# A change to a kernel

A Trainium2 kernel in raw Bass. Each change is traced through the code before it is run; then its result is given, and at the end why.

## The inputs

The reference program's inputs, by name, type and shape:

~~~text
L0_attn_hidden_states: float32 [2, 1024, 256]
L0_attn_Wqkv_w: float32 [4096, 256]
L0_attn_Wqkv_b: float32 [4096]
L0_attn_lambda_q1: float32 [128]
L0_attn_lambda_k1: float32 [128]
L0_attn_lambda_q2: float32 [128]
L0_attn_lambda_k2: float32 [128]
L0_attn_subln_w: float32 [256]
L0_attn_out_w: float32 [256, 2048]
L0_attn_out_b: float32 [256]
L0_ffn_W1: float32 [1024, 256]
L0_ffn_W2: float32 [256, 1024]
L0_ffn_W3: float32 [1024, 256]
L1_attn_Wq: float32 [256, 256]
L1_attn_bq: float32 [256]
L1_attn_Wk: float32 [256, 256]
L1_attn_bk: float32 [256]
L1_attn_Wv: float32 [256, 256]
L1_attn_bv: float32 [256]
L1_attn_Wo: float32 [256, 256]
L1_attn_bo: float32 [256]
L1_ffn_w12: float32 [8, 256, 256]
L1_ffn_w3: float32 [8, 256, 128]
L1_ffn_router_w: float32 [8, 256]
L1_ffn_expert_bias: float32 [8]
L1_ffn_sw1: float32 [1024, 256]
L1_ffn_sw2: float32 [1024, 256]
L1_ffn_sw3: float32 [256, 1024]
~~~

## The kernel

This version passes the check below. Parts that the changes do not touch are left out, as marked.

~~~python
from contextlib import ExitStack
import numpy as np
import concourse.bass as bass
from concourse import mybir
F32 = mybir.dt.float32
F32R = mybir.dt.float32r
BF16 = mybir.dt.bfloat16
ACT = mybir.ActivationFunctionType
ALU = mybir.AluOpType
AX = mybir.AxisListType
P = 128
B, T, HID = 2, 1024, 256
NT = T // P
KC = HID // P
# ... lines 15 to 40 left out
def program(nc, d, ctx):
    def sem(name):
        return ctx.enter_context(nc.semaphore(name))
    def sb(name, shape, dt=F32, scope=ctx):
        return scope.enter_context(nc.sbuf_tensor(name, shape, dt))
# ... lines 46 to 56 left out
    eps_col = sb("eps_col", [P, 1])
# ... lines 58 to 68 left out
    mv = sb("mv", [P, NT, 2])
    sd = sb("sd", [P, NT])
# ... lines 71 to 80 left out
        w2b = sb("w2b", [P, CH_F0, HID], F32, s)
        w2_h = sb("w2_h", [P, CH_F0, HID], F32R, s)
        w2_l = sb("w2_l", [P, CH_F0, HID], F32R, s)
    with ExitStack() as s:
        O = sb("O", [P, NT, 4, E0], F32, s)
        ssq = sb("ssq", [P, 2 * STEPS0], F32, s)
        orms = sb("orms", [P, 2, STEPS0], F32, s)
        orstd = sb("orstd", [P, STEPS0], F32, s)
        K_h = sb("K_h", [P, 2, T], F32R, s)
        K_l = sb("K_l", [P, 2, T], F32R, s)
        Q_h = sb("Q_h", [P, 2, 2, T], F32R, s)
        Q_l = sb("Q_l", [P, 2, 2, T], F32R, s)
        V_h = sb("V_h", [P, NT, E0], F32R, s)
        V_l = sb("V_l", [P, NT, E0], F32R, s)
        E1 = [sb(f"E1_{i}", [P, T], F32, s) for i in range(2)]
        E2 = [sb(f"E2_{i}", [P, T], F32, s) for i in range(2)]
        PT_h = [sb(f"PT_h{i}", [P, T], F32R, s) for i in range(2)]
        PT_l = [sb(f"PT_l{i}", [P, T], F32R, s) for i in range(2)]
        nmax = sb("nmax", [P, 4, 2], F32, s)
        lsum = sb("lsum", [P, 4, 2], F32, s)
        rsum = sb("rsum", [P, 8, 2], F32, s)
        mixc = sb("mixc", [P, 4], F32, s)
        sq_junk = sb("sq_junk", [P, E0], F32, s)
        Wo_raw = sb("Wo_raw", [P, 4, HID], F32, s)
        Wo_h = sb("Wo_h", [P, 4, HID], F32R, s)
        Wo_l = sb("Wo_l", [P, 4, HID], F32R, s)
        On = [sb(f"On{i}", [P, 2, E0], F32, s) for i in range(2)]
        OT_h = [sb(f"OT_h{i}", [P, 4, P], F32R, s) for i in range(2)]
        OT_l = [sb(f"OT_l{i}", [P, 4, P], F32R, s) for i in range(2)]
    s = ctx
    Vs = sb("Vs", [P, NT, 4, 32], F32, s)
    QS = sb("QS", [P, 4, T], F32R, s)
    nmax1_cols = sb("nmax1_cols", [P, NT, P], F32R, s)
# ... lines 114 to 119 stand in the diff
    Wb_raw = sb("Wb_raw", [P, KC, 4 * P], F32, s)
    Wb_h = sb("Wb_h", [P, KC, 4 * P], F32R, s)
    Wb_l = sb("Wb_l", [P, KC, 4 * P], F32R, s)
    with ExitStack() as s:
        silu_g = [sb(f"silu_g{i}", [P, HALF], F32, s) for i in range(2)]
        comb_bc = sb("comb_bc", [P, EXPERTS, NT, P], F32, s)
# ... lines 126 to 134 stand in the diff
        ta = sb("ta", [P, NT, EXPERTS], F32, s)
        tb = sb("tb", [P, NT, EXPERTS], F32, s)
        comb_oh = sb("comb_oh", [P, 2, NT, EXPERTS], F32, s)
        comb, oh = comb_oh[:, 0], comb_oh[:, 1]
        tm = sb("tm", [P, NT], F32, s)
        combT = sb("combT", [NT * EXPERTS, P], F32, s)
        Xn = sb("Xn", [P, NT, HID], F32, s)
    with ExitStack() as s:
        bb = sb("bb", [P, 4], F32, s)
        alibi = sb("alibi", [P, 2, T], F32, s)
        V1 = sb("V1", [P, NT, HID], F32, s)
        st_k = sb("st_k", [P, HALF], F32, s)
        st_q = sb("st_q", [P, HALF], F32, s)
        neg_k = sb("neg_k", [P, HALF], F32R, s)
        neg_q = sb("neg_q", [P, HALF], F32R, s)
        KS = sb("KS", [P, 2, T], F32R, s)
        PT = sb("PT", [P, PIECES1, HALF], F32, s)
        nmax1 = sb("nmax1", [P, NT], F32, s)
        nmax1_part = sb("nmax1_part", [P, 2, NT // 2], F32, s)
        rsum1 = sb("rsum1", [P, NT], F32, s)
        OTs = sb("OTs", [P, T], F32, s)
        O1 = sb("O1", [P, NT, HID], F32, s)
        O1T_h, O1T_l = QS[:, 0:KC], QS[:, KC:2 * KC]
    const_in = sem("const_in")
    w2_in = sem("w2_in")
    x_in = sem("x_in")
    out_done = sem("out_done")
    wa_in = sem("wa_in")
    ba_in = sem("ba_in")
    wo_in = sem("wo_in")
    w2_out = sem("w2_out")
    fw_in = [sem("fw_in0"), sem("fw_in1")]
    wb_in = sem("wb_in")
    wv_in = sem("wv_in")
    rw_in = sem("rw_in")
# ... lines 170 to 178 left out
    ln_ag = sem("ln_ag")
    ln_sd = sem("ln_sd")
# ... lines 181 to 232 left out
    rw_hi = sem("rw_hi")
# ... lines 234 to 280 left out
    def tile(i, n=P):
        return slice(i * n, (i + 1) * n)
# ... lines 283 to 332 left out
    LN_B = 4 * NT
# ... lines 334 to 338 left out
    def _(sp):
# ... lines 340 to 348 left out
            sp.dma_start(alibi[:], d["alibi"][g]).then_inc(bb_in, 16)
        def load_chunk(b, c, j, down):
            cc = b * CHUNKS + c
            sp.wait_ge(fw_lo, cc + 1)
            sp.dma_start(Fw_raw[j % 2][:, 0:2 * KC * P], d["fa"][c]).then_inc(fw_in[j % 2], 16)
            sp.dma_start(Fw_raw[j % 2][:, 2 * KC * P:], down).then_inc(fw_in[j % 2], 16)
        def load_x(b):
            sp.dma_start(Xn[:], d["x"][b].rearrange("(t p) n -> p t n", p=P)).then_inc(x_in, 16)
        sp.dma_start(w2a[:], d["w2"]).then_inc(w2_in, 16)
        sp.dma_start(hada_raw[:], d["hada"]).then_inc(w2_in, 16)
        load_x(0)
        for t, src in ((ident, "ident"), (mask_raw, "mask"), (bsel, "bsel"), (isum, "isum"),
                       (subln, "subln")):
            sp.dma_start(t[:], d[src]).then_inc(const_in, 16)
        for t, src in ((rows_bc, "rows"), (lam_in, "lam"), (rbias, "rbias"), (first, "first")):
            sp.dma_start(t[:], d[src].partition_broadcast(P)).then_inc(const_in, 16)
        load_wa(0)
        load_ba(0)
        sp.wait_ge(w2_ready, 4)
        sp.dma_start(d["w2s"].rearrange("c p n -> p c n"), w2b[:]).then_inc(w2_out, 16)
        sp.wait_ge(w2_out, 16)
        with sp.Fori(0, B) as b:
            with sp.Fori(0, GROUPS0) as g:
                it = b * GROUPS0 + g
                sp.wait_ge(wa_lo, 4 * it + 4)
                load_wa(g + 1)
                sp.wait_ge(pj_dve, it * UNITS_IT + UNITS_IT)
                sp.nop(nofuse=True)
                sp.wait_ge(wo_lo, it + 1)
                sp.dma_start(Wo_raw[:], d["wo0"][g]).then_inc(wo_in, 16)
                load_ba(g + 1)
            with sp.Fori(0, CH_F0 // QUAD) as q:
                sp.wait_ge(pv_done, GROUPS0 * STEPS0 * (b + 1))
# ... lines 382 to 387 stand in the diff
            with sp.Fori(0, GROUPS1 - 1) as g:
                it = b * GROUPS1 + g
                sp.wait_ge(wb_lo, it + 1)
                load_wb(g + 1)
                sp.wait_ge(uk_full, 4 * it + 4)
                sp.wait_ge(uq_full, 4 * it + 4)
                load_bb(g + 1)
# ... lines 395 to 401 stand in the diff
                    sp.wait_ge(ct_copy, b + 1)
                    sp.dma_start(d["combs"], combT[:]).then_inc(combt_out, 16)
                    sp.wait_ge(combt_out, 16 * b + 16)
                    for e in range(EXPERTS):
                        src = d["combs"].rearrange("(t e) p -> e t p", e=EXPERTS)[e]
                        sp.dma_start(comb_bc[:, e], src.partition_broadcast(P)).then_inc(comb_in, 16)
                load_chunk(b, CH_F0 + c, c, d["fb"][c])
            with sp.Fori(0, CH_ROUTED // QUAD) as q:
                for j in range(QUAD):
                    e = q * QUAD + j
                    load_chunk(b, CH_F0 + CH_SHARED + e, j, d["fb"][CH_SHARED + e])
            sp.wait_ge(ln_done, LN_B * b + LN_B)
            sp.dma_start(d["out"][b].rearrange("(t p) n -> p t n", p=P), X[:]).then_inc(out_done, 16)
# ... lines 415 to 422 stand in the diff
                    pe.wait_ge(gu_used, 2 * CHUNKS * b + 2)
                else:
                    pe.wait_ge(ln_done, LN_B * b + NT * (k - 1) + 2 * j + 2)
                for c in range(KC):
                    for r in range(2):
                        mm = nc.tensor.transpose(xt_bank[j][:, c * 2 * P + r * P:c * 2 * P + (r + 1) * P],
                                                 (X if k else Xn)[:, 2 * j + r, tile(c)], ident[:])
                mm.then_inc(xt_ps, 1)
        def wait_xt(b, k, h=1):
            pe.wait_ge(xt_lo, LN_B // 2 * b + 4 * k + 2 * h + 2)
        def project0(it, u):
            if u == 0:
                pe.wait_ge(wa_lo, 4 * it + 4)
            if u < UNITS0:
                if u >= 4:
                    pe.wait_ge(pj_dve, UNITS_IT * it + u - 3)
                w, n = tile(u // 2), tile(u % 2, HALF)
                for c in range(KC):
                    mm = pass3(pe, ring[u % 4], Wa_h[:, c, w], Wa_l[:, c, w], XT_h[:, c, n], XT_l[:, c, n],
                               c == 0, c == KC - 1)
            else:
                t, w = u - UNITS0, slice(UNITS0 // 2 * P, PROJ0)
                if t >= 2:
                    pe.wait_ge(pj_dve, UNITS_IT * it + u - 1)
                for c in range(KC):
                    mm = pass3(pe, v_bank(t), XT_h[:, c, tile(t)], XT_l[:, c, tile(t)],
                               Wa_h[:, c, w], Wa_l[:, c, w], c == 0, c == KC - 1)
            mm.then_inc(pj_mm, 1)
        def out_transpose(it, t, alone=False):
            pe.wait_ge(on_done, NT * it + t + 1)
            if t >= (2 if alone else 1):
                pe.wait_ge(ot_lo, NT * it + t - (1 if alone else 0))
            for c in range(4):
# ... lines 456 to 509 left out
                    mm = nc.tensor.transpose(ps[2][:, tile(kb)], E1[n % 2][:, tile(kb)], ident[:])
                mm.then_inc(pt_ps, 1)
            for s in range(STEPS0):
                if s >= 2:
                    transpose_p(s - 2)
                if s != NT:
                    scores(s)
                for t in v_tiles(s):
                    project0(it, UNITS0 + t)
                project_out(s, 0)
                if s >= 3:
                    weigh_values(s - 3)
                if s == NT:
                    scores(s)
                project_out(s, 1)
            for kind, n in tail0(last):
                if kind == "u":
                    if n % 2 == 0 and n < 4:
                        pe.wait_ge(exp_done[n // 2], STEPS0 * it + STEPS0)
                    project0(it + 1, n)
                elif kind == "t":
                    transpose_p(n)
                else:
                    weigh_values(n)
        def attn0_out(b):
            it = b * GROUPS0 + GROUPS0 - 1
            out_transpose(it, 0, True)
            for t in range(NT):
                if t + 1 < NT:
                    out_transpose(it, t + 1, True)
                if t >= 2:
                    pe.wait_ge(z_done, LN_B * b + t - 1)
                out_product(it, t)
        def gate_up(b, c, j, layer=None):
# ... lines 544 to 551 stand in the diff
                        w, n = tile(k * KC + kc), tile(h, HALF)
                        mm = pass3(pe, ps[2 + h][:, tile(k, HALF)], Fw_h[j][:, w], Fw_l[j][:, w],
                                   XT_h[:, kc, n], XT_l[:, kc, n], kc == 0, kc == KC - 1)
                    mm.then_inc(ready, 1)
        def down(b, c, j):
            cc = b * CHUNKS + c
            w = slice(2 * KC * P, FFN_COLS)
            for t in range(NT):
                if t % 4 == 0:
                    pe.wait_ge(h_lo, 2 * cc + t // 4 + 5)
                mm = pass3(pe, ring[t // 2][:, tile(t % 2, HID)], H_h[j % 2][:, tile(t)], H_l[j % 2][:, tile(t)],
                           Fw_h[j][:, w], Fw_l[j][:, w], False, True, skip_group_check=True)
                if t in (1, 3, 5):
                    mm.then_inc(y_bank, 1)
            mm.then_inc(down_mm, 1)
        def ffn(b, layer, c0, chunks):
            def body(q, last):
                for j in range(QUAD):
                    c = q * QUAD + (c0 + j)
                    if not (last and j == QUAD - 1):
                        gate_up(b, c + 1, (j + 1) % QUAD)
                    if j == 0:
                        pe.wait_ge(y_zero, 3 * b + 2 * layer + 1)
                    down(b, c, j)
            gate_up(b, c0, 0, layer)
            if layer == 1:
                router_weights(b)
            quads(pe, chunks // QUAD, body)
        def values1(b, t):
            if t == 0:
                pe.wait_ge(wv_lo, b + 1)
                wait_xt(b, 2, 0)
            if t >= 2:
# ... lines 585 to 658 left out
                for kind, n in slot1(j, last):
                    if kind == "a":
                        score_piece(H + 1, (j + 1) % 4, n)
                    elif kind == "t":
                        score_piece_t(H, j, n)
                    elif kind in ("uk", "uq"):
                        stack1(kind, 1 if j == 0 else 0, n, it + (0 if j == 0 else 1), H - (1 if j == 2 and n == 0 else 0))
                        stacked += kind == "uk"
                    elif kind == "n":
                        if stacked:
                            pe.wait_ge(uq_full, pieces + 2 - n)
                        pe.wait_ge(n_done, 2 * H + 2 - n)
                        max_rows(H + 1 - n, n)
                    elif kind == "v":
                        weigh_values(H, j, n)
                    elif kind == "o":
                        output(H - 1, pieces + stacked)
                    elif kind == "end":
                        output(H, pieces + (0 if last else 2))
        def attn1_out(b):
            pe.wait_ge(o1_done, HEADS1 * b + HEADS1 + 1)
            for j in range(NT // 2):
                for c in range(KC):
                    for r in range(2):
                        mm = nc.tensor.transpose(xt_bank[j][:, c * 2 * P + r * P:c * 2 * P + (r + 1) * P],
                                                 O1[:, 2 * j + r, tile(c)], ident[:])
                mm.then_inc(o1t_ps, 1)
            for t in range(NT):
                pe.wait_ge(o1t_lo, 4 * b + t // 2 + 1)
                for c in range(KC):
                    mm = pass3(pe, ring[t // 2][:, tile(t % 2, HID)], O1T_h[:, c, tile(t)], O1T_l[:, c, tile(t)],
                               Wv_h[:, 1, c, :], Wv_l[:, 1, c, :], c == 0, c == KC - 1)
                mm.then_inc(y1_mm, 1)
# ... lines 692 to 697 stand in the diff
                    mm = pass3(pe, ps[0][:, n], Rw_h[:, c, :], Rw_l[:, c, :], XT_h[:, c, n], XT_l[:, c, n],
                               c == 0, c == KC - 1)
                mm.then_inc(lg_mm, 1)
            for t in range(NT):
                if t % 4 == 0:
                    pe.wait_ge(lg_copy, 2 * b + t // 4 + 1)
                mm = nc.tensor.transpose(ps[1][:, tile(t)], LG[:, tile(t)], ident[:])
            mm.then_inc(lg_t, 1)
# ... lines 706 to 712 stand in the diff
            pe.wait_ge(xt_lo, q + 1)
            nc.tensor.matmul(xt_bank[q], hada[:], w2_h[:, n, :], start=True, stop=False)
            nc.tensor.matmul(xt_bank[q], hada[:], w2_l[:, n, :], start=False, stop=True).then_inc(pre_pe, 1)
        with pe.Fori(0, B) as b:
            wait_xt(b, 0)
            for u in range(UNITS0):
                project0(b * GROUPS0, u)
            pe.wait_ge(w2_ready, 4)
            pe.wait_ge(pre_dve, 13)
            attn0_group(b, 0, False, False)
            with pe.Fori(1, GROUPS0 - 1) as g:
# ... lines 724 to 734 stand in the diff
                elif kind == "V":
                    values1(b, n)
                elif kind == "a":
                    if n == PIECES1 - 1:
                        pe.wait_ge(o_zero, b + 1)
                        pe.wait_ge(v1_done, NT * b + NT)
                    score_piece(b * HEADS1, 0, n)
                elif kind == "n":
                    pe.wait_ge(uq_full, 4 * GROUPS1 * b + 2)
                    max_rows(b * HEADS1, n)
            with pe.Fori(0, GROUPS1 - 1) as g:
# ... lines 746 to 765 stand in the diff
                q = slice(2 * D0, UNITS0 // 2 * D0)
                nc.scalar.mul(Wa_raw[:, :, q], Wa_raw[:, :, q], SCALE0).then_inc(wa_scaled, 1)
                act.wait_ge(wa_scaled, it + 1)
            part = (slice(None), i // 2, tile(i % 2, PROJ0 // 2))
            nc.scalar.copy(Wa_h[part], Wa_raw[part]).then_inc(wa_hi, 1)
        def scale_ba(it):
            act.wait_ge(ba_in, 32 * it + 32)
            nc.scalar.mul(ba[:, 2:6], ba[:, 2:6], SCALE0).then_inc(ba_scaled, 1)
            act.wait_ge(ba_scaled, it + 1)
        def take0(it, u):
            if u < UNITS0:
                act.wait_ge(pj_mm, UNITS_IT * it + u + 1)
                dst = K_h[:, u // 2, tile(u % 2, HALF)] if u < 4 else \
                    Q_h[:, (u - 4) // 4, (u - 4) // 2 % 2, tile(u % 2, HALF)]
                nc.scalar.activation(dst, ring[u % 4], ACT.Identity, bias=ba[:, u // 2:u // 2 + 1]).then_inc(pj_hi, 1)
        def out_root(it):
            act.wait_ge(or_var, it + 1)
            nc.scalar.activation(orms[:, 1], orms[:, 0], ACT.Sqrt).then_inc(or_act, 1)
        def out_high(it, t, alone=False):
            if t >= 2:
                act.wait_ge(y_mm, NT * it + t - 1)
            act.wait_ge(ot_ps, NT * it + t + 1)
            nc.scalar.copy(OT_h[t % 2][:], out_bank(t, alone).rearrange("p (c n) -> p c n", c=4)).then_inc(ot_hi, 1)
        def attn0_group(b, g, out, last):
            it = b * GROUPS0 + g
            def project_out(s, late):
                for kind, t in out0(s, late) if out else ():
                    if kind == "t":
                        out_high(it - 1, t)
            def high(n):
                w = (n % NT + 1) * P
                act.wait_ge(pt_ps, STEPS0 * it + n + 1)
                if n >= 2:
                    act.wait_ge(pv_done, STEPS0 * it + n - 1)
                nc.scalar.copy(PT_h[n % 2][:, 0:w], ps[2][:, 0:w]).then_inc(pt_hi, 1)
# ... lines 801 to 805 left out
            for s in range(STEPS0):
# ... lines 807 to 811 left out
                for m, e in ((0, E1[s % 2]), (1, E2[s % 2])):
# ... lines 813 to 815 left out
                    nc.scalar.activation(e[:, 0:w], ps[m][:, 0:w], ACT.Exp, bias=nmax[:, s % 4, m:m + 1],
                                         accum_out=lsum[:, s % 4, m:m + 1]).then_inc(exp_done[m], 1)
                for t in v_tiles(s):
                    act.wait_ge(pj_dve, UNITS_IT * it + UNITS0 + t + 1)
                    nc.scalar.copy(V_h[:, t, :], O[:, t, bass.ds(g % 2 * 2 + 1, 1), :]).then_inc(v_hi, 1)
# ... lines 821 to 829 left out
            for kind, n in tail0(last):
# ... lines 831 to 834 left out
                else:
                    if n == STEPS0 - 2:
# ... lines 837 to 839 left out
                        nc.scalar.copy(Wo_h[:], Wo_raw[:]).then_inc(wo_hi, 1)
# ... lines 841 to 849 left out
        def ffn_split(b, c, j):
            cc = b * CHUNKS + c
            act.wait_ge(fw_in[j % 2], b * (CHUNKS * 16) + (c + (2 - j % 2)) * 16)
            nc.scalar.copy(Fw_h[j][:], Fw_raw[j % 2][:]).then_inc(fw_hi, 1)
        def ffn(b, c0, chunks, routed_from):
            def body(q, last, routed=False):
                for j in range(QUAD):
# ... lines 857 to 861 left out
                    for h in range(2):
# ... lines 863 to 869 left out
                        nc.scalar.copy(H_h[j % 2][:, tile(h, HALF)], Hf[j % 2][:, tile(h, HALF)]).then_inc(h_hi, 1)
            if routed_from is None:
# ... lines 872 to 877 left out
        def split_wb(it):
            act.wait_ge(wb_in, 16 * it + 16)
            nc.scalar.copy(Wb_h[:], Wb_raw[:]).then_inc(wb_hi, 1)
        def stack1(kind, p, h, it):
            done = 4 * it + 2 * p + h
            if kind == "uq":
# ... lines 884 to 886 left out
                nc.scalar.activation(st_q[:], ps[3][:, 0:HALF], ACT.Identity, bias=bb[:, p:p + 1]).then_inc(uq_full, 1)
                act.wait_ge(uq_full, done + 1)
                nc.scalar.mul(neg_q[:], st_q[:], bsel[:, 0:1]).then_inc(uq_neg, 1)
            elif kind == "zk":
                act.wait_ge(uk_full, done + 1)
                nc.scalar.mul(neg_k[:], st_k[:], bsel[:, 1:2]).then_inc(uk_neg, 1)
        def max_rows(H, j, h):
            rows = slice(j % 2 * SLOT1 + MAX_ROW, j % 2 * SLOT1 + MAX_ROW + 2)
            act.wait_ge(nt_ps, 2 * H + h + 1)
            nc.scalar.copy(QS[rows, j, tile(h, HALF)], ps[3][rows, 0:HALF]).then_inc(n_done, 1)
        def attn1_group(b, g, last):
            it = b * GROUPS1 + g
            for j in range(4):
                H = it * 4 + j
                if j == 1 and not last:
                    act.wait_ge(u_mm, 8 * it + 8)
                    split_wb(it + 1)
                for kind, n in slot1(j, last):
                    if kind == "t":
                        kb, a, z = t_piece(n)
                        if n % 4 == 0:
                            act.wait_ge(pv1_done, 3 * H + n // 4 + 1)
                        act.wait_ge(t_ready, PIECES1 * H + n + 1)
                        nc.scalar.activation(PT[:, n, a - (z - HALF):], ps[1][:, n % 2 * HALF + a - (z - HALF):(n % 2 + 1) * HALF],
                                             ACT.Exp, scale=SCALE1).then_inc(t_used, 1)
                    elif kind == "n":
                        max_rows(H + 1 - n, (j + 1 - n) % 4, n)
                    elif kind in ("uq", "zk"):
                        stack1(kind, 1 if j == 0 else 0, n, it + (0 if j == 0 else 1))
                    elif kind == "c" and n == 0:
                        act.wait_ge(pv1_done, 3 * H + 1 + 3)
                        nc.scalar.copy(OTs[:, 0:HALF], ps[2][:, 0:HALF]).then_inc(ots_done[0], 1)
        def attn1_out(b):
            for j in range(NT // 2):
                act.wait_ge(o1t_ps, 4 * b + j + 1)
# ... lines 922 to 933 stand in the diff
        for q in range(4):
            act.wait_ge(pre_pe, q + 1)
            nc.scalar.mul(w2b[:, tile(q, 2), :], xt_bank[q].rearrange("p (c n) -> p c n", c=2),
                          float((CH_F0 * P) ** -0.5)).then_inc(w2_ready, 1)
        act.wait_ge(pre_dve, 13)
        nc.scalar.activation(lam_exp[:], lam_sum[:], ACT.Exp).then_inc(pre_act, 1)
        with act.Fori(0, B) as b:
            for u in range(UNITS0):
                take0(b * GROUPS0, u)
            attn0_group(b, 0, False, False)
            with act.Fori(1, GROUPS0 - 1) as g:
# ... lines 945 to 958 stand in the diff
                elif kind == "n":
                    max_rows(b * HEADS1, 0, n)
# ... lines 961 to 978 stand in the diff
                                        XT_h[:, :, n].bitcast(F32), ALU.subtract).then_inc(xt_lo, 1)
        def residual(b, k, t, y):
            nc.vector.tensor_tensor(X[:, t, :], y, X[:, t, :], ALU.add).then_inc(z_done, 1)
        def stats(b, k, t):
            dve.wait_ge(z_done, LN_B * b + NT * k + t + 1)
            nc.vector.bn_stats(st[:, t, :], X[:, t, :]).then_inc(ln_st, 1)
        def moments(b, k, h):
            dve.wait_ge(ln_st, LN_B * b + NT * k + 4 * h + 4)
            dve.nop(nofuse=True)
            for t in range(4 * h, 4 * h + 4):
                nc.vector.bn_aggr(mv[:, t, :], st[:, t, :]).then_inc(ln_ag, 1)
        def layernorm(b, k, h):
            n = 8 * b + 2 * k + h + 1
            dve.wait_ge(ln_sd, n)
            nc.vector.reciprocal(rstd[:, tile(h, 4)], sd[:, tile(h, 4)]).then_inc(ln_rs, 1)
            dve.wait_ge(ln_rs, n)
            for t in range(4 * h, 4 * h + 4):
                nc.vector.tensor_scalar(X[:, t, :], X[:, t, :], mv[:, t, 0:1], rstd[:, t:t + 1], ALU.subtract,
                                        ALU.mult).then_inc(ln_done, 1)
        def add_norm(b, k, wait_tile, y):
            for t in range(NT):
                wait_tile(t)
                residual(b, k, t, y(t))
                if t >= 1:
                    stats(b, k, t - 1)
                if t == 4:
                    moments(b, k, 0)
                if t == 5:
# ... lines 1007 to 1012 stand in the diff
            at = (slice(None), u // 2) if u < 4 else (slice(None), (u - 4) // 4, (u - 4) // 2 % 2)
            at += (tile(u % 2, HALF),)
            dve.wait_ge(pj_hi, UNITS0 * it + u + 1)
            nc.vector.scalar_tensor_tensor(out=l[at], in0=ring[u % 4], scalar=ba[:, u // 2:u // 2 + 1],
                                           in1=h[at].bitcast(F32), op0=ALU.add,
                                           op1=ALU.subtract).then_inc(pj_dve, 1)
        def out_mean(it, g):
            dve.wait_ge(sq_done, STEPS0 * it + STEPS0 + 1)
            nc.vector.tensor_scalar(orms[:, 0], ssq[:, bass.ds(g % 2 * STEPS0, STEPS0)], 1.0 / E0, EPS, ALU.mult,
                                    ALU.add).then_inc(or_var, 1)
        def out_rstd(it):
            dve.wait_ge(or_act, it + 1)
            nc.vector.reciprocal(orstd[:], orms[:, 1]).then_inc(or_done, 1)
            dve.wait_ge(or_done, it + 1)
        def out_normalise(it, g, t):
            if t >= 2:
                dve.wait_ge(ot_ps, NT * it + t - 1)
            for h in range(2):
                ins = nc.vector.tensor_scalar(On[t % 2][:, h:h + 1, :], O[:, t, bass.ds(g % 2 * 2 + h, 1), :],
                                              orstd[:, h * NT + t:h * NT + t + 1], None, ALU.mult)
            ins.then_inc(on_done, 1)
        def out_low(it, t, alone=False):
            dve.wait_ge(ot_hi, NT * it + t + 1)
            nc.vector.tensor_tensor(OT_l[t % 2][:], out_bank(t, alone).rearrange("p (c n) -> p c n", c=4),
                                    OT_h[t % 2][:].bitcast(F32), ALU.subtract).then_inc(ot_lo, 1)
        def attn0_group(b, g, out, last):
            it = b * GROUPS0 + g
            def project_out(s, late):
                for kind, t in out0(s, late) if out else ():
                    if kind == "t":
                        out_low(it - 1, t)
                        if 1 <= t < NT - 1:
                            out_normalise(it - 1, g + 1, t + 1)
# ... lines 1046 to 1112 left out
        def ffn(b, layer, c0, chunks, routed):
            if not routed:
                if layer == 0:
# ... lines 1116 to 1118 left out
                if layer == 1:
# ... lines 1120 to 1219 left out
                done[0] += 1
                ins.then_inc(rt_dve, 1)
                dve.wait_ge(rt_dve, R_B * b + done[0])
            def over_e(a):
                return a[:].unsqueeze(2).to_broadcast([P, NT, EXPERTS])
            def over_t(a):
                return a[:].unsqueeze(1).to_broadcast([P, NT, EXPERTS])
            def pick_first_best(vals, tmp, dst):
                then(nc.vector.tensor_reduce(tm[:], vals, AX.X, ALU.max))
                then(nc.vector.tensor_tensor(tmp, vals, over_e(tm), ALU.is_equal))
                then(nc.vector.tensor_tensor(tmp, tmp, over_t(first), ALU.mult))
                then(nc.vector.tensor_reduce(tm[:], tmp, AX.X, ALU.max))
                then(nc.vector.tensor_tensor(dst, tmp, over_e(tm), ALU.is_equal))
            then(nc.vector.tensor_scalar(ta[:], ta[:], 1.0, None, ALU.add))
            then(nc.vector.reciprocal(sc[:], ta[:]))
            then(nc.vector.tensor_tensor(sel[:], sc[:], over_t(rbias), ALU.add))
            pick_first_best(sel[:], ta[:], oh)
            then(nc.vector.scalar_tensor_tensor(out=sel[:], in0=oh, scalar=-1e30, in1=sel[:], op0=ALU.mult,
                                                op1=ALU.add))
            pick_first_best(sel[:], ta[:], tb[:])
            then(nc.vector.tensor_tensor(oh, oh, tb[:], ALU.add))
            then(nc.vector.tensor_tensor(sc[:], sc[:], oh, ALU.mult))
            then(nc.vector.tensor_reduce(tm[:], sc[:], AX.X, ALU.add))
            then(nc.vector.tensor_scalar(tm[:], tm[:], 1e-9, None, ALU.add))
            then(nc.vector.reciprocal(tm[:], tm[:]))
            then(nc.vector.tensor_tensor(comb, sc[:], over_e(tm), ALU.mult))
            assert done[0] == R_B
        dve.wait_ge(w2_in, 32)
        src, dst = w2a, w2b
        for n, h in enumerate((1, 2, 4)):
            v, o = (a[:].rearrange("p (g r h) n -> p g r (h n)", r=2, h=h) for a in (src, dst))
            nc.vector.tensor_tensor(o[:, :, 0], v[:, :, 0], v[:, :, 1], ALU.add).then_inc(pre_dve, 1)
            nc.vector.tensor_tensor(o[:, :, 1], v[:, :, 0], v[:, :, 1], ALU.subtract).then_inc(pre_dve, 1)
# ... lines 1253 to 1259 stand in the diff
        nc.vector.tensor_tensor(w2_l[:], src[:], w2_h[:].bitcast(F32), ALU.subtract).then_inc(pre_dve, 1)
        dve.wait_ge(const_in, CONSTS * 16)
        nc.vector.memset(eps_col[:], EPS).then_inc(pre_dve, 1)
        nc.vector.tensor_copy(ident_bf[:], ident[:]).then_inc(pre_dve, 1)
        nc.vector.tensor_copy(mask_bf[:], mask_raw[:]).then_inc(pre_dve, 1)
        for k in range(2):
            nc.vector.tensor_tensor_reduce(out=lam_prod[:, k, :], in0=lam_in[:, 2 * k, :], in1=lam_in[:, 2 * k + 1, :],
                                           scale=1.0, scalar=0.0, op0=ALU.mult, op1=ALU.add,
                                           accum_out=lam_sum[:, k:k + 1]).then_inc(pre_dve, 1)
        nc.vector.tensor_scalar(subln[:], subln[:], 1.0 - LAMBDA_INIT, None, ALU.mult)
        dve.wait_ge(pre_act, 1)
        nc.vector.scalar_tensor_tensor(out=neglam[:], in0=lam_exp[:, 1:2], scalar=-LAMBDA_INIT, in1=lam_exp[:, 0:1],
                                       op0=ALU.add, op1=ALU.subtract).then_inc(pre_dve, 1)
        dve.wait_ge(pre_dve, 14)
        with dve.Fori(0, B) as b:
            for u in range(UNITS0):
                take0(b * GROUPS0, u)
            dve.wait_ge(w2_out, 16)
            attn0_group(b, 0, False, False)
            with dve.Fori(1, GROUPS0 - 1) as g:
# ... lines 1280 to 1289 stand in the diff
                    stack1(kind, 0, n, b * GROUPS1)
                elif kind == "V":
                    dve.wait_ge(v1_mm, NT * b + n + 1)
                    nc.vector.tensor_tensor(V1[:, n, :], ring[2 + n % 2][:, 0:HID], rows_bc[:, 2, :],
                                            ALU.add).then_inc(v1_done, 1)
                    if n == 0:
                        nc.vector.memset(ps[2][:, 0:HALF], 0.0).then_inc(o_zero, 1)
                elif kind == "a":
                    row_max(b * HEADS1, n)
            with dve.Fori(0, GROUPS1 - 1) as g:
# ... lines 1300 to 1311 stand in the diff
            return nc.gpsimd.tensor_tensor(dst, full, high.bitcast(F32), ALU.subtract)
        def split_wa(it, i):
            pool.wait_ge(wa_hi, 4 * it + i + 1)
            part = (slice(None), i // 2, tile(i % 2, PROJ0 // 2))
            low(Wa_l[part], Wa_raw[part], Wa_h[part]).then_inc(wa_lo, 1)
        def attn0_group(b, g):
            it = b * GROUPS0 + g
            for n in range(STEPS0):
                for t in v_tiles(n):
                    pool.wait_ge(v_hi, NT * it + t + 1)
                    low(V_l[:, t, :].unsqueeze(1), O[:, t, bass.ds(g % 2 * 2 + 1, 1), :],
                        V_h[:, t, :].unsqueeze(1)).then_inc(v_lo, 1)
                w = (n % NT + 1) * P
                e1, e2 = E1[n % 2][:, 0:w], E2[n % 2][:, 0:w]
                pool.wait_ge(mix_ready, STEPS0 * it + n + 1)
                pool.nop(nofuse=True)
                nc.gpsimd.tensor_scalar(e2, e2, mixc[:, n % 4:n % 4 + 1], 1.0, ALU.mult,
                                        ALU.mult).then_inc(mix_scaled, 1)
                pool.wait_ge(mix_scaled, STEPS0 * it + n + 1)
                nc.gpsimd.tensor_tensor(e1, e1, e2, ALU.add).then_inc(p_ready, 1)
                if n in SPLIT_STEPS:
                    split_wa(it + 1, SPLIT_STEPS.index(n))
            pool.wait_ge(wo_in, 16 * it + 16)
            pool.nop(nofuse=True)
            for c in range(KC):
                w = Wo_raw[:].rearrange("p (h c) n -> p c h n", c=KC)[:, c]
                nc.gpsimd.tensor_scalar(w, w, subln[:, c:c + 1], 1.0, ALU.mult, ALU.mult).then_inc(wo_scaled, 1)
            pool.wait_ge(wo_hi, it + 1)
            low(Wo_l[:], Wo_raw[:], Wo_h[:]).then_inc(wo_lo, 1)
        def ffn_split(b, c, j):
            pool.wait_ge(fw_hi, b * CHUNKS + c + 1)
            low(Fw_l[j][:], Fw_raw[j % 2][:], Fw_h[j][:]).then_inc(fw_lo, 1)
        def attn0_out(b):
# ... lines 1345 to 1406 left out
        with pool.Fori(0, B) as b:
# ... lines 1408 to 1428 left out
            pool.wait_ge(xt_ps, LN_B // 2 * b + 12)
            add_bias(X, 1)
            ffn_split(b, CH_F0, 0)
            pool.wait_ge(rw_in, 16 * b + 16)
            pool.wait_ge(rw_hi, b + 1)
            low(Rw_l[:], Rw_raw[:], Rw_h[:]).then_inc(rw_lo, 1)
            ffn(b, CH_F0, CH_SHARED + CH_ROUTED)
def kernel(**inputs):
# ... lines 1437 to 1442 left out
    w, bias = a["L0_attn_Wqkv_w"], a["L0_attn_Wqkv_b"]
    nq, nk = 2 * HEADS0 * D0, 2 * GROUPS0 * D0
    wa, ba, bva = [], [], []
    for g in [*range(GROUPS0), 0]:
# ... lines 1447 to 1449 left out
        ba.append(np.concatenate([bias[k], bias[q]]).reshape(6, P).T)
        bva.append(bias[v])
# ... lines 1452 to 1487 left out
    rw = np.zeros((P, KC, P), f32)
    rw[:, :, 0:EXPERTS] = rows(a["L1_ffn_router_w"])
# ... lines 1490 to 1492 left out
    arrays = {
# ... lines 1494 to 1500 left out
        "fa": np.stack(fa), "fb": fb, "rw": rw, "rbias": a["L1_ffn_expert_bias"],
# ... lines 1502 to 1518 left out
~~~

## The check

Each version is built for the chip and then run in the instruction-level simulator with its race detector on. The run must end, and the outputs must be finite and agree with the reference within bounds. A version can fail by a data race, a semaphore race, a deadlock, NaN or inf, wrong values, a read of memory that it has not written, or a refusal by the build. The simulator fills memory that was never written with NaN and refuses most reads of bytes that still belong to an earlier tile.

## Change 1, to the kernel above

~~~diff
--- before.py
+++ after.py
@@ -114,6 +114,9 @@
     Wv_raw = sb("Wv_raw", [P, 2, KC, HID], F32, s)
     Wv_h = sb("Wv_h", [P, 2, KC, HID], F32R, s)
     Wv_l = sb("Wv_l", [P, 2, KC, HID], F32R, s)
+    Rw_raw = sb("Rw_raw", [P, KC, P], F32, s)
+    Rw_h = sb("Rw_h", [P, KC, P], F32R, s)
+    Rw_l = sb("Rw_l", [P, KC, P], F32R, s)
     Fw_raw = [sb(f"Fw_raw{i}", [P, FFN_COLS], F32, s) for i in range(2)]
     Fw_h = [sb(f"Fw_h{i}", [P, FFN_COLS], F32R, s) for i in range(QUAD)]
     Fw_l = [sb(f"Fw_l{i}", [P, FFN_COLS], F32R, s) for i in range(QUAD)]
@@ -126,9 +129,6 @@
         Hf = [sb(f"Hf{i}", [P, T], F32, s) for i in range(2)]
         H_h = [sb(f"H_h{i}", [P, T], F32R, s) for i in range(2)]
         H_l = [sb(f"H_l{i}", [P, T], F32R, s) for i in range(2)]
-        Rw_raw = sb("Rw_raw", [P, KC, P], F32, s)
-        Rw_h = sb("Rw_h", [P, KC, P], F32R, s)
-        Rw_l = sb("Rw_l", [P, KC, P], F32R, s)
         LG = Hf[0]
         sc = sb("sc", [P, NT, EXPERTS], F32, s)
         sel = sb("sel", [P, NT, EXPERTS], F32, s)
@@ -382,6 +382,7 @@
                 for j in range(QUAD):
                     load_chunk(b, q * QUAD + j, j, d["w2s"][q * QUAD + j])
             sp.dma_start(Wv_raw[:], d["wvo"]).then_inc(wv_in, 16)
+            sp.dma_start(Rw_raw[:], d["rw"]).then_inc(rw_in, 16)
             load_wb(0)
             sp.wait_ge(z_done, LN_B * b + 2 * NT)
             load_bb(0)
@@ -395,7 +396,6 @@
             for c in range(2):
                 load_chunk(b, CH_F0 + c, c, d["fb"][c])
             sp.wait_ge(z_done, LN_B * b + 3 * NT)
-            sp.dma_start(Rw_raw[:], d["rw"]).then_inc(rw_in, 16)
             load_x(B - 1)
             for c in range(2, CH_SHARED):
                 if c == QUAD:
@@ -415,8 +415,8 @@
         sp.wait_ge(out_done, 16 * B + 1)
     @block.tensor
     def _(pe):
-        def transpose_x(b, k):
-            for j in range(NT // 2):
+        def transpose_x(b, k, h):
+            for j in (2 * h, 2 * h + 1):
                 if k == 0:
                     pe.wait_ge(const_in, CONSTS * 16)
                     pe.wait_ge(x_in, 16 * b + 16)
@@ -544,8 +544,9 @@
             cc = b * CHUNKS + c
             pe.wait_ge(fw_lo, cc + 3)
             for h in range(2):
-                if layer is not None:
-                    wait_xt(b, 2 * layer + 1, h)
+                if layer == 0:
+                    transpose_x(b, 1, h)
+                    wait_xt(b, 1, h)
                 pe.wait_ge(gu_used, 2 * cc + h + 1)
                 for k, ready in ((0, gate_mm), (1, up_mm)):
                     for kc in range(KC):
@@ -692,6 +693,7 @@
         def router(b):
             pe.wait_ge(rw_lo, b + 1)
             for h in range(2):
+                transpose_x(b, 3, h)
                 wait_xt(b, 3, h)
                 for c in range(KC):
                     n = tile(h, HALF)
@@ -706,7 +708,8 @@
         def router_weights(b):
             pe.wait_ge(rt_dve, R_B * b + R_B)
             nc.tensor.transpose(ps[0][:, 0:P], comb_oh[:].rearrange("p a t e -> p (a t e)"), ident[:]).then_inc(ct_ps, 1)
-        transpose_x(0, 0)
+        for h in range(2):
+            transpose_x(0, 0, h)
         pe.wait_ge(pre_dve, 8)
         for q in range(4):
             n = tile(q, 2)
@@ -724,11 +727,11 @@
                 attn0_group(b, g, True, False)
             attn0_group(b, GROUPS0 - 1, True, True)
             attn0_out(b)
-            transpose_x(b, 1)
             ffn(b, 0, 0, CH_F0)
-            transpose_x(b, 2)
+            transpose_x(b, 2, 0)
             for kind, n in FIRST1:
                 if kind == "uk" and n == 0:
+                    transpose_x(b, 2, 1)
                     wait_xt(b, 2)
                 if kind in ("uk", "uq"):
                     stack1(kind, 0, n, b * GROUPS1, b * HEADS1)
@@ -746,20 +749,19 @@
                 attn1_group(b, g, False)
             attn1_group(b, GROUPS1 - 1, True)
             attn1_out(b)
-            transpose_x(b, 3)
             router(b)
             ffn(b, 1, CH_F0, CH_SHARED + CH_ROUTED)
-            transpose_x(b + 1, 0)
+            for h in range(2):
+                transpose_x(b + 1, 0, h)
     @block.scalar
     def _(act):
-        def x_parts(b, k):
-            for j in range(NT // 2):
+        def x_parts(b, k, h):
+            for j in (2 * h, 2 * h + 1):
                 act.wait_ge(xt_ps, LN_B // 2 * b + 4 * k + j + 1)
                 nc.scalar.copy(XT_h[:, :, tile(j, 2 * P)], xt_bank[j].rearrange("p (c n) -> p c n", c=KC)).then_inc(xt_hi, 1)
-        def ln_sqrt(b, k):
-            for h in range(2):
-                act.wait_ge(ln_ag, LN_B * b + NT * k + 4 * h + 4)
-                nc.scalar.activation(sd[:, tile(h, 4)], mv[:, tile(h, 4), 1], ACT.Sqrt, bias=eps_col[:]).then_inc(ln_sd, 1)
+        def ln_sqrt(b, k, h):
+            act.wait_ge(ln_ag, LN_B * b + NT * k + 4 * h + 4)
+            nc.scalar.activation(sd[:, tile(h, 4)], mv[:, tile(h, 4), 1], ACT.Sqrt, bias=eps_col[:]).then_inc(ln_sd, 1)
         def split_wa(it, i):
             if i == 0:
                 act.wait_ge(wa_in, 16 * it + 16)
@@ -922,12 +924,11 @@
                 nc.scalar.copy(O1T_h[:, :, tile(j, 2 * P)],
                                xt_bank[j].rearrange("p (c n) -> p c n", c=KC)).then_inc(o1t_hi, 1)
         def router(b):
-            act.wait_ge(rw_in, 16 * b + 16)
-            nc.scalar.copy(Rw_h[:], Rw_raw[:]).then_inc(rw_hi, 1)
             act.wait_ge(lg_t, b + 1)
             nc.scalar.activation(ta[:], ps[1][:].rearrange("p (t n) -> p t n", t=NT)[:, :, 0:EXPERTS], ACT.Exp,
                                  scale=-1.0).then_inc(sig_exp, 1)
-        x_parts(0, 0)
+        for h in range(2):
+            x_parts(0, 0, h)
         for i in range(4):
             split_wa(0, i)
         scale_ba(0)
@@ -945,14 +946,16 @@
                 attn0_group(b, g, True, False)
             attn0_group(b, GROUPS0 - 1, True, True)
             attn0_out(b)
-            ln_sqrt(b, 0)
-            x_parts(b, 1)
+            for h in range(2):
+                ln_sqrt(b, 0, h)
+                x_parts(b, 1, h)
             ffn(b, 0, CH_F0, None)
             act.wait_ge(wv_in, 16 * b + 16)
             nc.scalar.copy(Wv_h[:], Wv_raw[:]).then_inc(wv_hi, 1)
             split_wb(b * GROUPS1)
-            ln_sqrt(b, 1)
-            x_parts(b, 2)
+            for h in range(2):
+                ln_sqrt(b, 1, h)
+                x_parts(b, 2, h)
             for kind, n in FIRST1:
                 if kind in ("uq", "zk"):
                     stack1(kind, 0, n, b * GROUPS1)
@@ -961,18 +964,23 @@
             with act.Fori(0, GROUPS1 - 1) as g:
                 attn1_group(b, g, False)
             attn1_group(b, GROUPS1 - 1, True)
+            act.wait_ge(rw_in, 16 * b + 16)
+            nc.scalar.copy(Rw_h[:], Rw_raw[:]).then_inc(rw_hi, 1)
             attn1_out(b)
             ffn_split(b, CH_F0, 0)
-            ln_sqrt(b, 2)
-            x_parts(b, 3)
+            for h in range(2):
+                ln_sqrt(b, 2, h)
+                x_parts(b, 3, h)
             router(b)
             ffn(b, CH_F0, CH_SHARED + CH_ROUTED, CH_F0 + CH_SHARED)
-            ln_sqrt(b, 3)
-            x_parts(b + 1, 0)
+            for h in range(2):
+                ln_sqrt(b, 3, h)
+            for h in range(2):
+                x_parts(b + 1, 0, h)
     @block.vector
     def _(dve):
-        def x_parts(b, k):
-            for j in range(NT // 2):
+        def x_parts(b, k, h):
+            for j in (2 * h, 2 * h + 1):
                 dve.wait_ge(xt_hi, LN_B // 2 * b + 4 * k + j + 1)
                 n = tile(j, 2 * P)
                 nc.vector.tensor_tensor(XT_l[:, :, n], xt_bank[j].rearrange("p (c n) -> p c n", c=KC),
@@ -1007,6 +1015,8 @@
                     layernorm(b, k, 0)
             stats(b, k, NT - 1)
             moments(b, k, 1)
+            if k < 3:
+                x_parts(b, k + 1, 0)
             layernorm(b, k, 1)
         def take0(it, u):
             h, l = (K_h, K_l) if u < 4 else (Q_h, Q_l)
@@ -1253,7 +1263,8 @@
             dve.wait_ge(pre_dve, 2 + 2 * n)
             src, dst = dst, src
             if n == 2:
-                x_parts(0, 0)
+                for h2 in range(2):
+                    x_parts(0, 0, h2)
         nc.vector.tensor_copy(hada[:], hada_raw[:]).then_inc(pre_dve, 1)
         nc.vector.tensor_copy(w2_h[:], src[:]).then_inc(pre_hi, 1)
         dve.wait_ge(pre_hi, 1)
@@ -1280,10 +1291,10 @@
                 attn0_group(b, g, True, False)
             attn0_group(b, GROUPS0 - 1, True, True)
             attn0_out(b)
-            x_parts(b, 1)
+            x_parts(b, 1, 1)
             ffn(b, 0, 0, CH_F0, False)
             ffn_out(b, 1, CH_F0)
-            x_parts(b, 2)
+            x_parts(b, 2, 1)
             dve.wait_ge(qs_zero, 6 * b + 6)
             for kind, n in FIRST1:
                 if kind in ("uk", "zq"):
@@ -1300,12 +1311,13 @@
                 attn1_group(b, g, False)
             attn1_group(b, GROUPS1 - 1, True)
             attn1_out(b)
-            x_parts(b, 3)
+            x_parts(b, 3, 1)
             router(b)
             ffn(b, 1, CH_F0, CH_SHARED, False)
             ffn(b, 1, CH_F0 + CH_SHARED, CH_ROUTED, True)
             ffn_out(b, 3, CHUNKS)
-            x_parts(b + 1, 0)
+            for h in range(2):
+                x_parts(b + 1, 0, h)
     @block.gpsimd
     def _(pool):
         def low(dst, full, high):
~~~

### Trace

1. Hunks in order.
 - `Rw_raw`, `Rw_h` and `Rw_l` leave the FFN scope for the `s = ctx` list, between `Wv_l` and `Fw_raw`.
 - SP issues the `Rw_raw` DMA after `Wv_raw` instead of after `z_done` 3*NT.
 - PE `transpose_x` takes `h` (j = 2h, 2h+1). `gate_up` does it for layer 0, `router` for k=3, and FIRST1 for the second half of k=2.
 - ACT `x_parts` and `ln_sqrt` go by half and alternate. The `Rw_h` copy moves before `attn1_out`.
 - DVE `add_norm` does `x_parts(b, k + 1, 0)` between `moments(b, k, 1)` and `layernorm(b, k, 1)` for k<3. The second halves are called afterwards.
 - The prologue and k=0 calls become two-half loops.

2. Addresses. The first scope closes before `Vs` is allocated, so `Vs` onward overlays it.
 - The shapes suggest E0=256, STEPS0=16, EXPERTS=8, FFN_COLS=768 and QUAD=4; the constants are left out.
 - Bytes from that base: `O` 0–32768, `K_h` 33088–41280, `K_l` to 49472, `Q_h` to 65856, `Q_l` to 82240, `V_h` to 90432, scope end 157152.
 - Overlay: `Wv_l` ends at 36864, `Rw_raw` 36864–37888, `Rw_h` to 38912, `Rw_l` to 39936. `Fw_raw` then starts at 39936 and `Wb_l` ends at 82944.
 - The FFN scope still ends at 154656, because what it loses the common part gains. The attention-1 scope ends near 152688 with 12 pieces. Both stay below 157152, so the peak does not grow.

3. Does the earlier `Rw_raw` DMA overwrite live data? It lands in `K_h`. SP has passed `sp.wait_ge(pv_done, GROUPS0 * STEPS0 * (b + 1))` and the chunk waits on `fw_lo`. All score matmuls precede the last weighted values on PE, whose matmuls complete in program order. K is dead by then. In the next batch `K_h` is written only after `pj_mm`, which follows the router on PE, and the router waited for `rw_lo`. That closes both directions.

4. The shifted buffers. `H_l` now covers 136192–144384, reaching over `Wo_h` and `Wo_l`. H is written after gate matmuls that PE issues after every `out_product`. `Fw_raw` covers K, free after `pv_done`. `alibi` lies over `silu_g` and `comb_bc`, and its load waits for `z_done` 2*NT. `Xn` keeps its place over `O1`, and its load waits for `z_done` 3*NT, after the output product. No moved buffer meets a live one.

5. `Rw` order. One DMA per batch gives `rw_in` 16b+16. ACT waits for that and copies, giving `rw_hi` b+1. Pool waits for both, giving `rw_lo`. Every `Rw` byte has its writer before `pe.wait_ge(rw_lo, b + 1)`.

6. Half protocol at k=1, b=0. DVE at t=5 runs `layernorm(0,0,0)`, giving `ln_done` 4. PE j=0 needs 2 and j=1 needs 4; `xt_ps` becomes 6. ACT, past `ln_sqrt(b,0,0)`, copies, giving `xt_hi` 6. DVE, past `moments(b,0,1)`, gives `xt_lo` 6, and `wait_xt(b,1,0)` needs 4+2=6. ACT `ln_sqrt(b,0,1)` waits for `ln_ag` 8, already issued by DVE. DVE `layernorm(b,0,1)` gives `ln_done` 8, PE makes j=2,3, and `xt_lo` reaches 8. There is no cycle among these three. At b=1, k=3 the numbers are 16+12+2=30 and 32, the same pattern.

7. New gate: PE now waits `pe.wait_ge(fw_lo, cc + 3)` before the k=1 transposes. Does ACT split chunk 0 before `x_parts(b,1,0)`? The ACT split call for layer 0 is in left-out lines. Layer 1 calls `ffn_split(b, CH_F0, 0)` outside the shared `ffn`, before `ln_sqrt(b, 2)`. The same `ffn` body therefore expects its first split to be done beforehand, and `attn0_out` is the place left for layer 0. SP loads chunk 0 after `pv_done`, with no dependence on norm 0. The printed lines show no cycle, though this is not wholly visible.

8. Router gate: PE waits for `rw_lo` before the k=3 transposes. Pool reaches it after `xt_ps` 16b+12, the split of chunk CH_F0 and `rw_hi`. ACT does both copies before `ln_sqrt(b, 2)`. SP loads that chunk and `Rw_raw` before its wait for `z_done` 3*NT. None needs a k=3 transpose, so it closes.

9. FIRST1, k=2. `values1` at t=0 waits for `wv_lo` b+1 and `wait_xt(b, 2, 0)`, so some V may precede "uk" 0. V 0 and V 1 write `ring[2]` and `ring[3]` freely. V 2 would wait on `v1_done`, which DVE raises only after `x_parts(b, 2, 1)`. Should V 2 stand before "uk" 0, that would deadlock; the order of FIRST1 is left out. The printed lines do not establish that order. `wv_lo` cannot sit behind Pool's wait for `xt_ps` 12, since after that wait only `add_bias(X, 1)`, the CH_F0 split, router work and the `ffn` call are printed, and the split's `fw_hi` follows all of attention 1.

10. PSUM overlap under interleaving. Could j=2,3 transposes land on results just written? The old `gate_up` wrote `ps[2]`, and the old router `ps[0]`, after waiting only for half 0 of XT, with banks 2 and 3 of `xt_bank` possibly unread. So `xt_bank[2]` and `[3]` lie outside `ps[2]` and `ps[0]`. The new transposes touch none of these while their readers are active.

11. Does half 0 permit overwriting y too soon? `x_parts(b, k+1, 0)` follows `stats(b,k,NT-1)`, which waits for `z_done` of all eight tiles. An `xt_lo` increment from it therefore implies every residual has read its bank. Router writes to `ps[0]` and V writes to the ring are ordered.

12. XT reuse. ACT rewrites columns 0–511 after `xt_ps`, raised behind all earlier XT readers on PE. Half 1 writes columns 512–1023; PE's half-0 products read 0–511. Layer 1's `gate_up` lost its wait, but PE has already passed `wait_xt(b, 3, 1)` in `router`. Pool's `add_bias(X, 1)` still waits for 16b+12, the last k=2 transpose.

13. Weighing. The riskiest new access is the early interleaved transpose and its XT write, closed by `stats`' `z_done` wait and by PE order. The remaining risk is a deadlock through the left-out FIRST1 order or the chunk-0 split. No fault follows from the printed lines, so a pass is the forecast.

Verdict before the run: it passes the check (chance of passing: 80 in 100).

### Result

The version passed the check.

## Why change 1 passed

A near version deadlocked:

~~~text
DeadlockException: Deadlock detected!
simulate(): machine quiescent with 8 timeline(s) still parked — deadlock:
  Core 0: PE waits for PL, PL waits for ACT, ACT waits for PE.
  The program has branches, so an instruction said to be still to come may never run.
  Core 0: PE is stuck at I-5553 (RegisterAlu, just before kernel.py:428): rw_lo (Sem180) is 0 and must be >= 1. PL I-12659 (TensorTensor, kernel.py:1324) would add 1, but PL is stuck at it.
  Core 0: PL is stuck at I-12659 (TensorTensor, kernel.py:1324): rw_hi (Sem179) is 0 and must be >= 1. ACT I-8564 (TensorCopy, kernel.py:928) would add 1, but comes 8 instructions after I-8548, where ACT is stuck.
[cut]
~~~

From that version to this one:

~~~diff
--- before.py
+++ after.py
@@ -115,4 +115,7 @@
     Wv_h = sb("Wv_h", [P, 2, KC, HID], F32R, s)
     Wv_l = sb("Wv_l", [P, 2, KC, HID], F32R, s)
+    Rw_raw = sb("Rw_raw", [P, KC, P], F32, s)
+    Rw_h = sb("Rw_h", [P, KC, P], F32R, s)
+    Rw_l = sb("Rw_l", [P, KC, P], F32R, s)
     Fw_raw = [sb(f"Fw_raw{i}", [P, FFN_COLS], F32, s) for i in range(2)]
     Fw_h = [sb(f"Fw_h{i}", [P, FFN_COLS], F32R, s) for i in range(QUAD)]
@@ -127,7 +130,4 @@
         H_h = [sb(f"H_h{i}", [P, T], F32R, s) for i in range(2)]
         H_l = [sb(f"H_l{i}", [P, T], F32R, s) for i in range(2)]
-        Rw_raw = sb("Rw_raw", [P, KC, P], F32, s)
-        Rw_h = sb("Rw_h", [P, KC, P], F32R, s)
-        Rw_l = sb("Rw_l", [P, KC, P], F32R, s)
         LG = Hf[0]
         sc = sb("sc", [P, NT, EXPERTS], F32, s)
@@ -383,4 +383,5 @@
                     load_chunk(b, q * QUAD + j, j, d["w2s"][q * QUAD + j])
             sp.dma_start(Wv_raw[:], d["wvo"]).then_inc(wv_in, 16)
+            sp.dma_start(Rw_raw[:], d["rw"]).then_inc(rw_in, 16)
             load_wb(0)
             sp.wait_ge(z_done, LN_B * b + 2 * NT)
@@ -396,5 +397,4 @@
                 load_chunk(b, CH_F0 + c, c, d["fb"][c])
             sp.wait_ge(z_done, LN_B * b + 3 * NT)
-            sp.dma_start(Rw_raw[:], d["rw"]).then_inc(rw_in, 16)
             load_x(B - 1)
             for c in range(2, CH_SHARED):
@@ -925,6 +925,4 @@
                                xt_bank[j].rearrange("p (c n) -> p c n", c=KC)).then_inc(o1t_hi, 1)
         def router(b):
-            act.wait_ge(rw_in, 16 * b + 16)
-            nc.scalar.copy(Rw_h[:], Rw_raw[:]).then_inc(rw_hi, 1)
             act.wait_ge(lg_t, b + 1)
             nc.scalar.activation(ta[:], ps[1][:].rearrange("p (t n) -> p t n", t=NT)[:, :, 0:EXPERTS], ACT.Exp,
@@ -967,4 +965,6 @@
                 attn1_group(b, g, False)
             attn1_group(b, GROUPS1 - 1, True)
+            act.wait_ge(rw_in, 16 * b + 16)
+            nc.scalar.copy(Rw_h[:], Rw_raw[:]).then_inc(rw_hi, 1)
             attn1_out(b)
             ffn_split(b, CH_F0, 0)
~~~

The riskiest point is PE's `router`. `pe.wait_ge(rw_lo, b + 1)` now stands before `transpose_x(b, 3, h)`, so anything needed for `rw_lo` must not need a k=3 transpose. In the near version the `Rw_h` copy stood at the head of ACT's `router`, behind both `x_parts(b, 3, h)`.

The message shows the cycle: PE waits for `rw_lo`, PL for `rw_hi`, the ACT copy comes after the instruction where ACT is stuck, and ACT waits for PE. The printed part of the message does not name ACT's wait; it is likely `act.wait_ge(xt_ps, ...)` in `x_parts(b, 3, 0)`, which only PE's held transposes can satisfy.

Here ACT runs `nc.scalar.copy(Rw_h[:], Rw_raw[:]).then_inc(rw_hi, 1)` before `attn1_out(b)`, which breaks the cycle. The copy needs `rw_in` early, so the DMA also moved ahead of SP's wait for `z_done` 3*NT. Left behind that wait, it would need residuals that lie beyond ACT's blocked copy (not run). Early data also needs storage outside the scope that attention 1 overlays, hence the moved allocations.

In the kernel before the change, `transpose_x(b, 3)` preceded `router(b)` on PE, so the late copy was harmless. The deciding rule comes from code and message: no signal may be produced, on any queue, behind a wait that its own waiter satisfies only after it has waited for that signal.

On a chip. No chip run of this version is shown, and a pass in the simulator leaves that open.

The trace in hindsight. The forecast was right. Step 8 decided it: it put both ACT copies before `ln_sqrt(b, 2)` and the SP load before `z_done` 3*NT, and found that none needs a k=3 transpose. Steps 2 to 4 closed the storage move by bytes, and step 6 the half counts (6 and 8, then 30 and 32). Step 7 rested on the left-out layer-0 split, step 9 on the unseen order of FIRST1 and unprinted waits for V, and step 10 inferred the bank layout from the earlier code. The pass settles, in the simulator, that neither of the first two places deadlocks and that the interleaved transposes raise no reported bank conflict. Step 13 named the early transpose as riskiest, while the near run broke at the `rw_lo` wait of step 8.

To carry over. When a producer step is moved behind an existing wait on one engine, follow that wait's whole chain through the other queues and check that none of its links stands behind a wait for the moved step. If a copy is hoisted to break such a cycle, check that its DMA and its storage are available that early too.
